# A change to a kernel

A Trainium2 kernel in raw Bass. Each change is traced through the code before it is run; then its result is given, and at the end why.

## The inputs

From the reference program:

~~~python
kernel_name = 'mk_gnn_resnorm_d4_gnn_r32_c984d5'
~~~

The reference program's inputs, by name, type and shape:

~~~text
x: float32 [3125, 32]
src: int32 [100000]
dst: int32 [100000]
edge_type_86: int32 [100000]
L0_gnn_weight: float32 [16, 32, 32]
L0_gnn_w_comp: float32 [86, 16]
L0_gnn_self_loop_weight: float32 [32, 32]
L0_gnn_A1_w: float32 [32, 32]
L0_gnn_A1_b: float32 [32]
L0_gnn_A2_w: float32 [32, 32]
L0_gnn_A2_b: float32 [32]
L0_gnn_rel_emb: float32 [86, 32]
L2_gnn_attn_w: float32 [64]
~~~

## The kernel

This version passes the check below. Parts that the changes do not touch are left out, as marked.

~~~python
from contextlib import ExitStack
from math import sqrt
import concourse.bass as bass
from concourse import mybir
F32, I32 = mybir.dt.float32, mybir.dt.int32
I8, BF16, F16, FP8, U8 = mybir.dt.int8, mybir.dt.bfloat16, mybir.dt.float16, mybir.dt.float8e4, mybir.dt.uint8
ALU, ACT, AX = mybir.AluOpType, mybir.ActivationFunctionType, mybir.AxisListType
P = 128
NODES, FEAT = 3125, 32
BLOCKS = -(-NODES // P)
NODES_PAD = BLOCKS * P
EDGES = 100000
TILES = -(-EDGES // P)
RELS, BASES = 86, 16
ROW = 64
BANK = 512
# ... lines 17 to 22 left out
EDGE_COLS = 4
EDGES_PAD = TILES * P
SLOTS = 4
GROUPS = -(-TILES // SLOTS)
WINDOW = SLOTS * P
GROUPED = GROUPS * WINDOW
PAGE = 20
STARTS = (0, 1, 5, 9)
WIDTH = 11
HOTS = WIDTH + 1
PAIR_DSTS = (8, WIDTH, WIDTH, HOTS)
PAIRS = PAGE * BLOCKS
LINE = 7
# ... lines 36 to 52 stand in the diff
SIDE = RELS + PAGE
PROJ = 2 * FEAT + SCORED
PROJ_AT, PROJ_PER_BANK = 100, 5
# ... lines 56 to 58 left out
PARTS = 2 * FEAT + 1
PART_SCALE = 128.0
SET = 4
SETS = -(-BLOCKS // SET)
SUM_AT = 72
SOFT = FEAT + 1
SOFT_SCALE = 8192.0
SOFT_PER_BANK = 7
# ... lines 67 to 69 left out
DEGREES_BEFORE = (5, 15, 16)
SRC_NORM_MAX, DST_NORM_MAX = 0.945, 100.0
SUM_BANKS = 8 - SET
EARLY = 5 * SET
# ... lines 74 to 79 stand in the diff
    def __init__(self, eng, sem):
        self.eng, self.sem, self.count, self.loops = eng, sem, 0, []
# ... lines 82 to 86 left out
    def link(self, instruction):
        self.step(instruction)
        self.wait()
# ... lines 90 to 100 left out
class Carver:
    def __init__(self, whole, words):
        self.whole, self.words, self.at = whole, words, 0
    def cut(self, cols, dt=F32, n=P, n0=0):
        size = {F32: 4, I32: 4, BF16: 2, F16: 2, FP8: 1, U8: 1}[dt]
        words = -(-cols * size // 4)
        ap = self.whole[n0:n0 + n, self.at:self.at + words]
# ... lines 108 to 114 stand in the diff
        def sb(name, shape, dt=F32):
# ... lines 116 to 121 stand in the diff
        agg_table = nc.dram_tensor("agg_table", [NODES_PAD, FEAT], F32, kind="Internal").ap()
        line_table = nc.dram_tensor("line_table", [2, GROUPED], BF16, kind="Internal").ap()
        rel_table = nc.dram_tensor("rel_table", [RELS, REL_ROW], F32, kind="Internal").ap()
# ... lines 125 to 128 left out
        work = sb("work", [P, BLOCKS, FEAT])
# ... lines 130 to 148 left out
        hot_no = sb("hot_no", [P, HOTS], BF16)
        side_no = sb("side_no", [P, 2])
# ... lines 151 to 163 left out
        last_no, last_src = old.cut(BLOCKS, I32), old.cut(BLOCKS, I32)
        zeros = old.cut(BANK)
# ... lines 166 to 172 stand in the diff
        base_t = stay.cut(GROUPS + 1, I32)
# ... lines 174 to 179 stand in the diff
        xT = prep.cut(NODES_PAD, n=FEAT + 1)
        dst_t, next_t = [prep.cut(GROUPS * SLOTS, I32).rearrange("p (g k) -> p g k", k=SLOTS) for _ in range(2)]
        block_of = prep.cut(GROUPS * SLOTS, I32).rearrange("p (g k) -> p g k", k=SLOTS)
        bad_words = prep.cut(GROUPS * SLOTS)
        bad = bad_words.rearrange("p (g k) -> p g k", k=SLOTS)
        row_of = bad_words.bitcast(I32).rearrange("p (g k) -> p g k", k=SLOTS)
# ... lines 186 to 191 stand in the diff
        rel_rest = prep.cut(REL_COLS, n=RELS)
        norm_parts = prep.cut(2 * FEAT + 4, n=1)
        sweep = Carver(arena, ARENA)
        sweep.at = stay.at
# ... lines 196 to 200 left out
        pair_hot = sweep.cut(2 * SLOTS * HOTS * BLOCKS, BF16).rearrange("p (h k v) -> p h k v", h=2, k=SLOTS)
        row_hot = sweep.cut(2 * SLOTS * P, BF16).rearrange("p (h k v) -> p h k v", h=2, k=SLOTS)
        mixed = sweep.cut(2 * SLOTS * HOTS * MIXES).rearrange("p (h k d m) -> p h k d m", h=2, k=SLOTS, d=HOTS)
        sumsT = sweep.cut(2 * BATCH * PAGE * MIXES).rearrange("p (h d m) -> p h d m", h=2, m=MIXES)
        squares = sweep.cut(PAIRS, BF16)
        page_fp8 = sweep.cut(PAGES * PAIRS, FP8)
# ... lines 207 to 215 stand in the diff
        restart = dense.cut(BLOCKS * FEAT).rearrange("p (b f) -> p b f", b=BLOCKS)
        keep, unscale = dense.cut(BLOCKS), dense.cut(BLOCKS)
        counted = dense.cut(NODES, BF16)
# ... lines 219 to 241 left out
        ps = ctx.enter_context(nc.psum_tensor("ps", [P, 8 * BANK], F32))
        def ps_block(b, cols, n=P, first_bank=0):
            at = first_bank * BANK + b * ROW
            return ps[0:n, at:at + cols]
        def ps_blocks(cols, b0, b1, n=P):
# ... lines 247 to 268 left out
        gathered = [sem(f"gathered_{u}") for u in range(AHEAD)]
# ... lines 270 to 275 left out
        squared, counts_copied = sem("squared"), sem("counts_copied")
        score_ready, weight_ready = sem("score_ready"), sem("weight_ready")
# ... lines 278 to 283 stand in the diff
        dense_steps = sem("dense_steps")
# ... lines 285 to 303 left out
        rows_in = [sem(f"rows_in_{p}") for p in range(6)]
# ... lines 305 to 311 left out
        lastT_out, lastT_ready, current_out = sem("lastT_out"), sem("lastT_ready"), sem("current_out")
# ... lines 313 to 324 stand in the diff
                if_sorted()
# ... lines 326 to 332 left out
        def _(sp):
# ... lines 334 to 340 stand in the diff
                     (rel_side[:, SCORED:REL_COLS], w_comp),
                     (wc[:], w_comp_t), (wb[:], weight), (sl[:], self_loop),
                     (attn[:], attn_w.to_broadcast([P, 2 * FEAT]))]
# ... lines 344 to 346 left out
            assert len(loads) == LOADS
            for dst, src in loads:
# ... lines 349 to 354 stand in the diff
            sp.dma_start(feat_table.rearrange("(b p) c -> p b c", p=P), rows[:]).then_inc(rows_stored, 16)
# ... lines 356 to 361 stand in the diff
                    sp.wait_ge(moved_copied, c + 1)
                    if g >= 1:
                        sp.wait_ge(rows_paged, 16 * g)
                    sp.dma_start(agg_table[bass.ds(base, PAGE), :], agg_rows[n * PAGE:(n + 1) * PAGE, c % ROW_PAGES, :])\
                      .then_inc(rows_paged, 16)
                for g in range(GROUPS):
# ... lines 368 to 377 left out
                        sp.wait_ge(fetched, g - SIDES + 1)
# ... lines 379 to 386 stand in the diff
                sp.dma_start(agg[:, 0:BLOCKS - 1, 0:FEAT], agg_table[0:(BLOCKS - 1) * P, :].rearrange("(b p) f -> p b f", p=P))\
# ... lines 388 to 394 left out
            def run_general():
# ... lines 396 to 398 left out
                def load_tiles(base):
                    with sp.Fori(0, TILES) as t:
                        sp.wait_ge(tile_done, t + (base + 1))
                        sp.dma_start(edge[:], edges[bass.ds(t * P, P), :]).then_inc(edge_in, 16)
# ... lines 403 to 420 left out
        def _(pool):
# ... lines 422 to 432 left out
            def gather(to, table, index, done):
                pool.indirect_dma_start(to, None, table, bass.IndirectOffsetOnAxis(ap=index, axis=0)).then_inc(done, 16)
# ... lines 435 to 441 stand in the diff
                gather_group(g)
            def run_sweep():
                for g in range(AHEAD, GROUPS):
                    pool.wait_ge(mixed_used, g - AHEAD + 1)
# ... lines 446 to 450 left out
            def run_general():
# ... lines 452 to 476 left out
                with pool.Fori(0, STEPS) as s:
# ... lines 478 to 481 left out
                    pool.sem_clear(rows_in[P_PROP])
# ... lines 483 to 486 left out
        def _(pe):
            pe.wait_ge(inputs_loaded, 16 * LOADS)
            pe.wait_ge(constants_made, CONSTANTS)
            for b in range(BLOCKS):
                mm = nc.tensor.matmul(ps[0:FEAT, b * P:(b + 1) * P], x[:, b, :], ident[:], start=True, stop=True)
                if b % 4 == 3 or b == BLOCKS - 1:
                    mm.then_inc(xT_out, 1)
# ... lines 494 to 498 left out
            for b in range(BLOCKS):
                if b % 4 == 0:
                    pe.wait_ge(xT_ready, b // 4 + 1)
                mm = nc.tensor.matmul(ps[:, proj_at(b):proj_at(b) + PROJ], xT[:, b * P:(b + 1) * P], a12[:],
                                      start=True, stop=True)
                if b % PROJ_PER_BANK == PROJ_PER_BANK - 1:
                    mm.then_inc(projected, 1)
# ... lines 506 to 508 left out
            def run_sweep():
                pe.wait_ge(sweep_cleared, 1)
                def fetch(g):
# ... lines 512 to 516 left out
                    for k in range(SLOTS):
                        at = FETCHED + g % 2 * BANK + k * REL_COLS
                        e = g % LINE * WINDOW + k * P
                        for j in range(3):
                            mm = nc.tensor.matmul(ps[:, at:at + REL_COLS], lines[:, c % 2, e:e + P], side[:, g % SIDES, j, :],
                                                  start=(j == 0), stop=(j == 2))
                    mm.then_inc(fetched, 1)
                def clear(at, cols):
                    nc.tensor.matmul(ps[:, at:at + cols], nothing[:, 0:P], nothing[:, 0:cols], start=True, stop=False)
                def count(g):
                    pe.wait_ge(pairs_ready, g + 1)
                    pe.wait_ge(row_hot_ready, g + 1)
                    at, h = COUNTS + g % 2 * BANK, g % 2
                    for k in range(SLOTS):
                        first, n = STARTS[k] * BLOCKS, min(PAIR_DSTS[k], WIDTH) * BLOCKS
                        mm = nc.tensor.matmul(ps[:, at + first:at + first + n], row_hot[:, h, k, :], pair_hot[:, h, k, 0:n],
                                              start=False, stop=(k == SLOTS - 1))
                    if g + 1 < GROUPS:
                        if g >= 1:
                            pe.wait_ge(counts_copied, g)
                        to = COUNTS + (g + 1) % 2 * BANK
                        clear(to, PAIRS)
                        mm = nc.tensor.matmul(ps[:, to:to + BLOCKS], row_hot[:, h, SLOTS - 1, :],
                                              pair_hot[:, h, SLOTS - 1, WIDTH * BLOCKS:HOTS * BLOCKS], start=False, stop=False)
                    mm.then_inc(pairs_used, 1)
                def sum_mixed(g):
                    pe.wait_ge(mixed_ready, g + 1)
                    at, h, u = MIXED + g % 2 * BANK, g % 2, g % AHEAD
                    for q in range(SLOTS):
                        first = STARTS[q] * MIXES
                        mm = nc.tensor.matmul(ps[q * FEAT:(q + 1) * FEAT, at + first:at + first + WIDTH * MIXES],
                                              xp[:, u, q, 0:FEAT], mixed[:, h, q, 0:WIDTH, :].rearrange("p d m -> p (d m)"),
                                              start=False, stop=True, tile_position=(0, q * FEAT))
                    if g + 1 < GROUPS:
                        if g >= 1:
                            pe.wait_ge(sumsT_copied, g)
                        to = MIXED + (g + 1) % 2 * BANK
                        clear(to, PAGE * MIXES)
                        q = SLOTS - 1
# ... lines 556 to 561 stand in the diff
                    for m in range(MIXES):
                        mm = nc.tensor.matmul(ps[0:BATCH * PAGE, MOVED:MOVED + FEAT], sumsT[:, c % 2, :, m], mix[:, m, :],
                                              start=(m == 0), stop=(m == MIXES - 1))
                    mm.then_inc(moved_out, 1)
                clear(COUNTS, PAIRS)
                clear(MIXED, PAGE * MIXES)
                fetch(0)
                count(0)
                for g in range(GROUPS):
# ... lines 571 to 576 stand in the diff
                times_bases(BATCHES - 1)
                pe.wait_ge(flags_counted, 1)
                nc.tensor.matmul(ps[:, SMALL:SMALL + 1], ones[:], flag_parts[:, 0:1], start=True, stop=True)\
                  .then_inc(flags_summed, 1)
            def run_dense():
                def neighbour_sum(before, half, cols):
                    for n in range(SETS):
# ... lines 584 to 587 left out
                        for first, last in spans:
                            for j in blocks:
                                at = sum_at(n, j % SET)
                                for b in range(first, last):
                                    if n == 0 and j == 0 and b % SET == 0:
                                        pe.wait_ge(parts_ready, before + (b // SET + 1))
                                    mm = nc.tensor.matmul(ps[:, at:at + cols], adj[:, b, j * P:(j + 1) * P],
                                                          parts[:, half, b, 0:cols],
                                                          start=(b == 0), stop=(b == BLOCKS - 1))
                        mm.then_inc(set_summed, 1)
                neighbour_sum(0, 1, PARTS)
                pe.wait_ge(s_dst_ready, 1)
                for b in range(BLOCKS):
                    mm = nc.tensor.matmul(ps[:, b * P:(b + 1) * P], s_dst[:, b:b + 1].to_broadcast([P, P]), ident[:],
                                          start=True, stop=True)
                    if b % 4 == 3 or b == BLOCKS - 1:
                        mm.then_inc(score_row_out, 1)
# ... lines 605 to 610 left out
                for b in range(BLOCKS):
# ... lines 612 to 615 left out
                    for j in range(BLOCKS):
                        for h in range(2):
                            mm = nc.tensor.matmul(ps[0:rows_of(j), soft_at(j):soft_at(j) + 2 * SOFT],
                                                  above[:, b % MASKS, j * P:j * P + rows_of(j)],
                                                  soft_parts[:, b, h].rearrange("p e c -> p (e c)"), start=False, stop=False)
                    mm.then_inc(above_used, 1)
                for at in SOFT_BANKS:
                    mm = nc.tensor.matmul(ps[:, at:at + SOFT_PER_BANK * 2 * SOFT], zero_row[0:1, 0:P], zero_row[0:1, :],
                                          start=False, stop=True)
                mm.then_inc(soft_summed, 1)
                for s in range(STEPS):
                    neighbour_sum((s + 1) * SETS, s % 2, 2 * FEAT)
            def run_general():
                for c in range(FEAT * FEAT // BANK):
                    mm = nc.tensor.matmul(ps[0:RELS, c * BANK:(c + 1) * BANK], wc[:], wb[:, c * BANK:(c + 1) * BANK],
                                          start=True, stop=True)
                mm.then_inc(relations_out, 1)
                pe.sem_inc(tile_done, 1)
                def edge_sums(p, tile):
# ... lines 635 to 637 left out
                    with pe.Fori(0, TILES) as t:
# ... lines 639 to 642 left out
                        mm.then_inc(tile_done, 1)
                    for c, w in CHUNKS:
                        mm = nc.tensor.matmul(ps[0:cols, c:c + w], zeros[:, 0:cols], zeros[:, 0:w], start=False, stop=True)
                    mm.then_inc(sums_out, 1)
                def to_nodes(p, nth):
# ... lines 648 to 652 left out
                    mm.then_inc(nodes_out, 1)
                def top_to_nodes(nth):
# ... lines 655 to 659 left out
                    mm.then_inc(top_out, 1)
                for p in range(P_PROP):
# ... lines 662 to 665 left out
                    if p == P_REL:
# ... lines 667 to 669 left out
                        for b in range(BLOCKS):
                            mm = nc.tensor.matmul(ps[0:FEAT, b * P:(b + 1) * P], last_row[:, b, 0:FEAT], ident[:],
                                                  start=True, stop=True)
                        mm.then_inc(lastT_out, 1)
                        pe.wait_ge(lastT_ready, 1)
                        for b in range(BLOCKS):
                            mm = nc.tensor.matmul(ps_block(b, FEAT), lastT[:, b * P:(b + 1) * P], sl[:],
                                                  start=True, stop=True)
                        mm.then_inc(current_out, 1)
# ... lines 679 to 686 left out
        def _(act):
# ... lines 688 to 691 left out
            a.copy(rel_side[:, 0:SCORED], ps[0:RELS, SMALL + 64:SMALL + 64 + SCORED]).then_inc(small_copied, 1)
            a.copy(rows[:, :, 0:FEAT], x[:])
            for nth, c in enumerate(range(0, NODES_PAD, BANK)):
                w = min(BANK, NODES_PAD - c)
                act.wait_ge(xT_out, nth + 1)
                a.copy(xT[0:FEAT, c:c + w], ps[0:FEAT, c:c + w]).then_inc(xT_ready, 1)
# ... lines 698 to 701 left out
            for n in range(BLOCKS // PROJ_PER_BANK):
                own = slice(n * PROJ_PER_BANK, (n + 1) * PROJ_PER_BANK)
# ... lines 704 to 706 left out
            def run_sweep():
# ... lines 708 to 718 left out
                def copy_counts(g):
                    act.wait_ge(pairs_used, g + 1)
                    at = COUNTS + g % 2 * BANK
                    a.activation(squares, ps[:, at:at + PAIRS], ACT.Square, accum_out=square_sums[:, g:g + 1])\
                     .then_inc(squared, 1)
                    if g >= PAGES:
                        act.wait_ge(pages_moved, g - PAGES + 1)
                    a.activation(pages[:, g % PAGES], ps[:, at:at + PAIRS].rearrange("p (d b) -> p b d", d=PAGE), ACT.Copy,
                                 saturate=False).then_inc(counts_copied, 1)
                    act.wait_ge(squared, g + 1)
                def copy_sums(g):
                    act.wait_ge(mixed_used, g + 1)
                    c, n = g // BATCH, g % BATCH
                    if n == 0 and c >= 2:
                        act.wait_ge(moved_out, c - 1)
                    at = MIXED + g % 2 * BANK
                    a.copy(sumsT[:, c % 2, n * PAGE:(n + 1) * PAGE, :].rearrange("p d m -> p (d m)"),
                           ps[:, at:at + PAGE * MIXES]).then_inc(sumsT_copied, 1)
                def copy_moved(c):
                    act.wait_ge(moved_out, c + 1)
                    if c >= ROW_PAGES:
                        act.wait_ge(rows_paged, 16 * BATCH * (c - ROW_PAGES + 1))
                    a.copy(agg_rows[:, c % ROW_PAGES, :], ps[0:BATCH * PAGE, MOVED:MOVED + FEAT]).then_inc(moved_copied, 1)
                def move_page(g):
                    base = act.value_load(base_t[0:1, g:g + 1], min_val=0, max_val=NODES_PAD - PAGE)
                    act.wait_ge(counts_copied, g + 1)
                    if g >= 1:
                        act.wait_ge(pages_moved, g)
                    a.activation(adj_bytes[:, :, bass.ds(base, PAGE)], page_bytes[:, g % PAGES], ACT.Copy)\
# ... lines 748 to 750 left out
                for g in range(GROUPS):
# ... lines 752 to 754 left out
                    if g + 2 < GROUPS:
                        make_rows(g + 2)
                    copy_counts(g)
                    if g >= 1:
                        copy_sums(g - 1)
                    if g % BATCH == 2 and g > BATCH:
                        copy_moved(g // BATCH - 1)
                    if g >= DELAY:
                        move_page(g - DELAY)
                copy_sums(GROUPS - 1)
                for g in range(GROUPS - DELAY, GROUPS):
                    move_page(g)
                copy_moved(BATCHES - 1)
            def run_dense():
# ... lines 769 to 777 left out
                first, second, third = DEGREES_BEFORE
# ... lines 779 to 783 left out
                for c, (at, w) in enumerate(CHUNKS):
                    act.wait_ge(score_row_out, c + 1)
                    a.copy(score_row[:, at:at + w], ps[:, at:at + w]).then_inc(score_row_copied, 1)
# ... lines 787 to 792 left out
                a.copy(soft_parts[:, :, 0].rearrange("p b e c -> p e b c"), scaled).then_inc(high_ready, 1)
# ... lines 794 to 809 left out
            def run_general():
# ... lines 811 to 818 left out
                with act.Fori(0, TILES) as t:
                    act.wait_ge(score_out, t + (TILES + 1))
# ... lines 821 to 832 left out
        def _(dve):
# ... lines 834 to 847 left out
            def split(link, whole, rest, to):
                link(v.tensor_copy(to[0], whole))
                link(v.tensor_tensor(rest, whole, to[0], ALU.subtract))
                link(v.tensor_copy(to[1], rest))
                link(v.tensor_tensor(to[2], rest, to[1], ALU.subtract))
# ... lines 853 to 859 left out
            dve.wait_ge(edges_loaded, 16 * EDGE_LOADS)
            link(v.tensor_copy(line_parts[:, 0, :], rel_line))
            of_group = [LINE_ROWS, LINE_GROUPS, WINDOW]
            by_group = dst_line.rearrange("p (g e) -> p g e", g=LINE_GROUPS)
# ... lines 864 to 869 stand in the diff
                                            op0=ALU.add, op1=ALU.subtract))
            link(v.tensor_tensor(carried, dst_t[:, :, SLOTS - 1], next_base, ALU.is_equal))
# ... lines 872 to 895 left out
            by_slot = src_t.rearrange("p (g k) -> p g k", k=SLOTS)
            dve.wait_ge(src_loaded, 16)
            link(v.tensor_scalar(block_of, by_slot, 7, None, ALU.logical_shift_right))
            link(v.tensor_scalar(row_of, by_slot, P - 1, None, ALU.bitwise_and))
# ... lines 900 to 908 stand in the diff
            split(link, q_whole, q_rest, [q_parts[:, :, j, 0:SCORED] for j in range(3)])
# ... lines 910 to 922 left out
            link(v.tensor_copy(flags[0:1, 0:1], wide[:, 0:1]))
# ... lines 924 to 929 stand in the diff
                chain = Chain(dve, sweep_steps)
                link, step = chain.link, chain.step
                hot_no_ps, next_no_ps = [ps[:, HOT_NO_AT + n * HOTS:HOT_NO_AT + (n + 1) * HOTS] for n in range(2)]
                link(v.tensor_copy(hot_no_ps, hot_no[:]))
# ... lines 934 to 939 stand in the diff
                    c = g // LINE
                    if g % LINE == 0:
                        dve.wait_ge(line_in[c % 2], 32 * (c // 2 + 1))
                    own = lines[:, c % 2, g % LINE * WINDOW:(g % LINE + 1) * WINDOW]
                    v.tensor_scalar(own, own, side_no[0:SIDE, 1:2], None, ALU.is_equal).then_inc(lines_ready, 1)
# ... lines 945 to 961 left out
                def fetched_of(g):
                    at = FETCHED + g % 2 * BANK
# ... lines 964 to 974 stand in the diff
                        dve.wait_ge(mixed_used, g - 1)
                    n = [P, SLOTS, HOTS]
# ... lines 977 to 983 left out
                    v.tensor_tensor(mixed[:, g % 2, :, :, 0:BASES],
                                    fetched_of(g)[:, :, SCORED:REL_COLS].unsqueeze(2).to_broadcast(n),
                                    weighted.unsqueeze(3).to_broadcast(n), ALU.mult).then_inc(mixed_ready, 1)
# ... lines 987 to 990 left out
                for g in range(GROUPS):
# ... lines 992 to 994 left out
                    if g + LINE_AHEAD < GROUPS:
# ... lines 996 to 1002 stand in the diff
                dve.sem_inc(flags_counted, 1)
# ... lines 1004 to 1006 left out
            def run_dense():
# ... lines 1008 to 1023 left out
                HIGH, LOW, COUNT = slice(0, FEAT), slice(FEAT, 2 * FEAT), slice(2 * FEAT, PARTS)
# ... lines 1025 to 1086 left out
                for b in range(BLOCKS):
                    if b >= MASKS:
                        dve.wait_ge(above_used, b - MASKS + 1)
                    if b in BY_SCALAR:
                        n = BY_SCALAR.index(b)
                        dve.wait_ge(scalar_masks, n + 1)
                        v.scalar_tensor_tensor(out=above_words[:, b % MASKS, 0:words], in0=mask_words[:, 2 + n % 2, 0:words],
                                               scalar=all_but_lowest, in1=adj_ints[:, b, 0:words],
                                               op0=ALU.bitwise_and, op1=ALU.bitwise_and).then_inc(above_ready, 1)
                    else:
# ... lines 1097 to 1101 left out
                        v.tensor_tensor(above_words[:, b % MASKS, 0:words], mask_words[:, n % 2, 0:words],
                                        adj_ints[:, b, 0:words], ALU.bitwise_and).then_inc(above_ready, 1)
# ... lines 1104 to 1158 left out
            def run_general():
# ... lines 1160 to 1200 left out
                with dve.Fori(0, TILES) as t:
                    chain.enter(t, TILES, 12)
                    dve.wait_ge(rows_in[P_REL], t * 48 + 48)
# ... lines 1204 to 1244 left out
                def value_tiles(p):
                    with dve.Fori(0, TILES) as t:
                        chain.enter(t, TILES, 3)
                        dve.wait_ge(rows_in[p], t * 16 + 16)
# ... lines 1249 to 1269 left out
                with dve.Fori(0, TILES) as t:
                    chain.enter(t, TILES, 6)
                    dve.wait_ge(rows_in[P_MAX], t * 32 + 32)
# ... lines 1273 to 1282 left out
                with dve.Fori(0, TILES) as t:
                    chain.enter(t, TILES, 7)
                    dve.wait_ge(rows_in[P_SOFT], t * 32 + 32)
# ... lines 1286 to 1289 left out
                    dve.wait_ge(weight_out, t + (TILES + 1))
# ... lines 1291 to 1344 left out
def kernel(**inputs):
# ... lines 1346 to 1349 left out
    x_pad = np.zeros((NODES_PAD, FEAT), x.dtype)
    x_pad[:NODES] = x
    edges = np.zeros((EDGES_PAD, EDGE_COLS), np.int32)
# ... lines 1353 to 1355 left out
    grouped = np.zeros((GROUPED, 3), np.int32)
    grouped[:, 0:2] = NOWHERE
    grouped[:EDGES] = edges[:EDGES, 0:3]
    after = np.full((GROUPED,), NOWHERE, np.int32)
    after[:-1] = grouped[1:, 1]
    bases = np.full((P, GROUPS + 1), NOWHERE, np.int32)
# ... lines 1362 to 1365 left out
        return np.concatenate([np.asarray(inputs[w]).T, np.asarray(inputs[b])[None]], 0)
# ... lines 1367 to 1372 stand in the diff
        "weight": np.asarray(inputs["L0_gnn_weight"]).reshape(BASES, FEAT * FEAT),
# ... lines 1374 to 1385 left out
    gnn(nc, out=out, **aps)
    r = run_bass_kernel_spmd(nc, [arrays], core_ids=[0])
    return r.results[0]["out"][:NODES]
~~~

## The check

Each version is built for the chip and then run in the instruction-level simulator with its race detector on. The run must end, and the outputs must be finite and agree with the reference within bounds. A version can fail by a data race, a semaphore race, a deadlock, NaN or inf, wrong values, a read of memory that it has not written, or a refusal by the build. The simulator fills memory that was never written with NaN and refuses most reads of bytes that still belong to an earlier tile.

## Change 1, to the kernel above

~~~diff
--- before.py
+++ after.py
@@ -36,17 +36,22 @@
 LINES = GROUPS // LINE
 BATCH = 4
 BATCHES = GROUPS // BATCH
-AHEAD = 21
+AHEAD = 14
 SIDES = 14
 PAGES = 8
 DELAY = 2
 ROW_PAGES = 6
 STORE_DELAY = SIDES + 10
+SRC_LINE_DELAY = 6
 LINE_AHEAD = 4
 LINE_ROWS = 98
 LINE_GROUPS = GROUPS // LINE_ROWS
 NOWHERE = NODES_PAD - 1
-ROWS_BY_SCALAR = 1
+ROWS_BY_SCALAR = 2
+PICK_EVERY, PICKS = 3, 2
+LOW, HIGHS = 4, 7
+LOW_BITS = 9
+SRC_LINES = 2
 MIXES = BASES + 1
 SCORED = FEAT + 1
 REL_COLS = SCORED + BASES
@@ -74,6 +79,8 @@
 P_REL, P_SUM, P_MAX, P_SOFT, P_OUTDEG, P_PROP = range(6)
 ROWS_GATHERED = {P_REL: 3, P_SUM: 1, P_MAX: 2, P_SOFT: 2, P_OUTDEG: 0, P_PROP: 1}
 SUM_COLS = {P_REL: FEAT, P_SUM: FEAT + 1, P_SOFT: FEAT + 1, P_OUTDEG: 1, P_PROP: FEAT}
+PICKED = [g for g in range(PICK_EVERY, GROUPS, PICK_EVERY) if (g + 1) * SLOTS <= TILES]
+assert LOW * P == 1 << LOW_BITS and LOW * HIGHS >= BLOCKS
 def rows_of(b):
     return min(P, NODES - b * P)
 class Chain:
@@ -108,7 +115,7 @@
         self.at += words
         assert self.at <= self.words, (self.at, self.words)
         return (ap if dt == F32 else ap.bitcast(dt))[:, 0:cols]
-def gnn(nc, x_pad, edges, src_cols, dst_cols, next_cols, bases, dst_rows_in, rel_rows_in, a1_rows, a2_rows, rel_emb_cols,
+def gnn(nc, x_pad, edges, src_cols, dst_cols, next_cols, bases, src_rows_in, dst_rows_in, rel_rows_in, a1_rows, a2_rows, rel_emb_cols,
          weight, w_comp, w_comp_t, self_loop, a1_t, a2_t, rel_emb, attn_w, out):
     ctx = ExitStack()
     with ctx:
@@ -116,6 +123,7 @@
             return ctx.enter_context(nc.sbuf_tensor(name, shape, dt))
         def sem(name):
             return ctx.enter_context(nc.semaphore(name))
+        src_table = nc.dram_tensor("src_table", [GROUPS, LOW * PICKS * P], F16, kind="Internal").ap()
         feat_table = nc.dram_tensor("feat_table", [NODES_PAD, ROW], F32, kind="Internal").ap()
         dst_table = nc.dram_tensor("dst_table", [NODES_PAD, FEAT], F32, kind="Internal").ap()
         dst_parts = nc.dram_tensor("dst_parts", [NODES_PAD, 3 * REL_COLS], BF16, kind="Internal").ap()
@@ -166,7 +174,7 @@
         edge, src_row, dst_row = old.cut(EDGE_COLS, I32), old.cut(ROW), old.cut(FEAT)
         score_g, edge_no, val = old.cut(4), old.cut(1), old.cut(FEAT + 1)
         start_g = old.cut(BLOCKS * FEAT).rearrange("p (b f) -> p b f", b=BLOCKS)
-        ARENA = 21650
+        ARENA = 22400
         arena = sb("arena", [P, ARENA])
         stay = Carver(arena, ARENA)
         src_t = stay.cut(GROUPS * SLOTS, I32)
@@ -174,6 +182,7 @@
         row_f, pair_of, dst_off, last_off_1 = [stay.cut(GROUPS * SLOTS).rearrange("p (g k) -> p g k", k=SLOTS)
                                             for _ in range(4)]
         xp = stay.cut(AHEAD * SLOTS * SCORED).rearrange("p (u k c) -> p u k c", u=AHEAD, k=SLOTS)
+        high_hot = stay.cut(len(PICKED) * PICKS * HIGHS, BF16).rearrange("p (n s h) -> p n s h", n=len(PICKED), s=PICKS)
         side = stay.cut(SIDES * 3 * REL_COLS, BF16, n=SIDE).rearrange("p (u j c) -> p u j c", u=SIDES, j=3)
         prep = Carver(arena, ARENA)
         prep.at = stay.at
@@ -186,6 +195,9 @@
         carried = prep.cut(GROUPS)
         rel_line, dst_line = [prep.cut(LINE_GROUPS * WINDOW, I32, n=LINE_ROWS) for _ in range(2)]
         line_parts = prep.cut(2 * LINE_GROUPS * WINDOW, BF16, n=LINE_ROWS).rearrange("p (j e) -> p j e", j=2)
+        src_line = prep.cut(LINE_GROUPS * PICKS * P, I32, n=LINE_ROWS).rearrange("p (g e) -> p g e", g=LINE_GROUPS)
+        src_line_parts = prep.cut(LINE_GROUPS * LOW * PICKS * P, F16, n=LINE_ROWS)\
+            .rearrange("p (g j e) -> p g j e", g=LINE_GROUPS, j=LOW)
         q_whole, q_rest = [prep.cut(BLOCKS * SCORED).rearrange("p (b c) -> p b c", b=BLOCKS) for _ in range(2)]
         q_parts = prep.cut(BLOCKS * 3 * REL_COLS, BF16).rearrange("p (b j c) -> p b j c", b=BLOCKS, j=3)
         rel_parts = prep.cut(3 * REL_COLS, BF16, n=RELS).rearrange("p (j c) -> p j c", j=3)
@@ -207,9 +219,15 @@
         pages = page_fp8.rearrange("p (u b d) -> p u b d", u=PAGES, d=PAGE)
         page_bytes = page_fp8.bitcast(U8).rearrange("p (u b d) -> p u b d", u=PAGES, d=PAGE)
         agg_rows = sweep.cut(ROW_PAGES * FEAT, n=BATCH * PAGE).rearrange("p (h f) -> p h f", f=FEAT)
+        src_lines = sweep.cut(SRC_LINES * LOW * PICKS * P, F16)
+        src_hot = src_lines.bitcast(BF16).rearrange("p (h j e) -> p h j e", h=SRC_LINES, j=LOW)
+        src_lines = src_lines.rearrange("p (h e) -> p h e", h=SRC_LINES)
+        x_parts = sweep.cut(3 * BLOCKS * FEAT, BF16).rearrange("p (j b f) -> p j b f", j=3, b=BLOCKS)
+        picked = sweep.cut(PICKS * HIGHS * FEAT).rearrange("p (s h f) -> p s h f", s=PICKS, h=HIGHS)
         nothing = sweep.cut(BANK, BF16, n=1)
         square_sums = sweep.cut(GROUPS)
-        HOT_NO_AT = 7 * BANK + 256
+        PICKED_AT = 7 * BANK
+        HOT_NO_AT = 7 * BANK + 480
         COUNTS, FETCHED, MIXED, MOVED, SMALL = [bank * BANK for bank in (0, 2, 4, 6, 7)]
         dense = Carver(arena, ARENA)
         parts = dense.cut(2 * BLOCKS * (PARTS + 1), F16).rearrange("p (s b c) -> p s b c", s=2, b=BLOCKS)
@@ -278,6 +296,9 @@
         mixed_ready, mixed_used, sumsT_copied = sem("mixed_ready"), sem("mixed_used"), sem("sumsT_copied")
         moved_out, moved_copied, pages_moved = sem("moved_out"), sem("moved_copied"), sem("pages_moved")
         rows_paged, agg_loaded = sem("rows_paged"), sem("agg_loaded")
+        src_lines_made, src_lines_stored = sem("src_lines_made"), sem("src_lines_stored")
+        src_line_in = [sem(f"src_line_in_{h}") for h in range(SRC_LINES)]
+        src_hot_ready, picks_out, picks_read = sem("src_hot_ready"), sem("picks_out"), sem("picks_read")
         sweep_cleared = sem("sweep_cleared")
         sweep_steps = sem("sweep_steps")
         flags_counted, flags_summed = sem("flags_counted"), sem("flags_summed")
@@ -313,12 +334,14 @@
         root_in, root_out = sem("root_in"), sem("root_out")
         result_ready, stored = sem("result_ready"), sem("stored")
         LOADS = 19
-        EDGE_LOADS = 5
+        EDGE_LOADS = 6
         CONSTANTS = 6
         serial = {p: p * TILES for p in range(6)}
         summed = [p for p in range(6) if p != P_MAX]
         nth_sum = {p: n + 1 for n, p in enumerate(summed)}
         TABLES = {P_REL: 2, P_SUM: 3, P_MAX: 5, P_SOFT: 6, P_OUTDEG: 6, P_PROP: 7}
+        def gathered_tiles(g):
+            return min(SLOTS - PICKS if g in PICKED else SLOTS, TILES - g * SLOTS)
         def either(eng, if_sorted, if_counted, otherwise):
             eng.wait_ge(flag_ready, 1)
             with eng.If(eng.value_load(flags[0:1, 0:1], min_val=0, max_val=1) == 0):
@@ -334,7 +357,8 @@
             sp.dma_start(src_t, src_cols).then_inc(src_loaded, 16)
             for to, of in ((dst_t, dst_cols.rearrange("p (g k) -> p g k", k=SLOTS)),
                            (next_t, next_cols.rearrange("p (g k) -> p g k", k=SLOTS)), (base_t, bases),
-                           (dst_line, dst_rows_in), (rel_line, rel_rows_in)):
+                           (dst_line, dst_rows_in), (rel_line, rel_rows_in),
+                           (src_line, src_rows_in.rearrange("p (g e) -> p g e", g=LINE_GROUPS)[:, :, WINDOW - PICKS * P:])):
                 sp.dma_start(to, of).then_inc(edges_loaded, 16)
             loads = [(x[:], x_pad.rearrange("(b p) f -> p b f", p=P)), (a12[:, 0:FEAT], a1_t), (a12[:, FEAT:2 * FEAT], a2_t),
                      (a1_n[:], a1_rows), (a2_n[:], a2_rows), (rel_emb_t[:], rel_emb_cols),
@@ -349,6 +373,9 @@
                 sp.dma_start(dst, src).then_inc(inputs_loaded, 16)
             sp.wait_ge(lines_made, 1)
             sp.dma_start(line_table.rearrange("j (p e) -> p j e", p=LINE_ROWS), line_parts).then_inc(lines_stored, 16)
+            sp.wait_ge(src_lines_made, 1)
+            sp.dma_start(src_table.rearrange("(p g) (j e) -> p g j e", p=LINE_ROWS, j=LOW), src_line_parts)\
+              .then_inc(src_lines_stored, 16)
             sp.wait_ge(parts_split, 1)
             sp.dma_start(dst_parts.rearrange("(b p) (j c) -> p b j c", p=P, j=3), q_parts).then_inc(parts_stored, 16)
             sp.wait_ge(rows_made, 1)
@@ -356,6 +383,13 @@
             def run_sweep():
                 sp.wait_ge(lines_stored, 16)
                 sp.wait_ge(parts_stored, 16)
+                sp.wait_ge(src_lines_stored, 16)
+                def load_src_line(g):
+                    n = PICKED.index(g)
+                    if n >= SRC_LINES:
+                        sp.wait_ge(picks_out, n - SRC_LINES + 1)
+                    sp.dma_start(src_lines[:, n % SRC_LINES, :], src_table[g:g + 1, :].to_broadcast([P, LOW * PICKS * P]))\
+                      .then_inc(src_line_in[n % SRC_LINES], 16)
                 def store_rows(g):
                     c, n = g // BATCH, g % BATCH
                     base = sp.value_load(base_t[0:1, g:g + 1], min_val=0, max_val=NODES_PAD - PAGE)
@@ -379,8 +413,13 @@
                     base = sp.value_load(base_t[0:1, g:g + 1], min_val=0, max_val=NODES_PAD - PAGE)
                     sp.dma_start(side[RELS:SIDE, g % SIDES].rearrange("d j c -> d (j c)"),
                                  dst_parts[bass.ds(base, PAGE), :]).then_inc(side_in[g % SIDES], 16)
+                    if g - SRC_LINE_DELAY in PICKED:
+                        load_src_line(g - SRC_LINE_DELAY)
                     if g >= STORE_DELAY:
                         store_rows(g - STORE_DELAY)
+                for g in range(GROUPS - SRC_LINE_DELAY, GROUPS):
+                    if g in PICKED:
+                        load_src_line(g)
                 for g in range(GROUPS - STORE_DELAY, GROUPS):
                     store_rows(g)
                 sp.wait_ge(rows_paged, 16 * GROUPS)
@@ -435,7 +474,7 @@
             def hold():
                 pool.sem_inc(turns, 1)
             def gather_group(g):
-                for t in range(g * SLOTS, min((g + 1) * SLOTS, TILES)):
+                for t in range(g * SLOTS, g * SLOTS + gathered_tiles(g)):
                     gather(xp[:, g % AHEAD, t % SLOTS, 0:FEAT], x_pad, src_t[:, t:t + 1], gathered[g % AHEAD])
             pool.wait_ge(src_loaded, 16)
             for g in range(AHEAD):
@@ -556,6 +595,20 @@
                         mm = nc.tensor.matmul(ps[q * FEAT:(q + 1) * FEAT, to:to + MIXES], xp[:, u, q, 0:FEAT],
                                               mixed[:, h, q, WIDTH, :], start=False, stop=False, tile_position=(0, q * FEAT))
                     mm.then_inc(mixed_used, 1)
+                def pick(g):
+                    n = PICKED.index(g)
+                    pe.wait_ge(src_hot_ready, n + 1)
+                    if n >= 1:
+                        pe.wait_ge(picks_read, n)
+                    for k in range(PICKS):
+                        for low in range(LOW):
+                            rows_in = x_parts[:, :, low::LOW, :]
+                            at, cols = PICKED_AT + k * HIGHS * FEAT, len(range(low, BLOCKS, LOW)) * FEAT
+                            for j in range(3):
+                                mm = nc.tensor.matmul(ps[:, at:at + cols], src_hot[:, n % SRC_LINES, low, k * P:(k + 1) * P],
+                                                      rows_in[:, j], start=(low == 0 and j == 0),
+                                                      stop=(low == LOW - 1 and j == 2))
+                    mm.then_inc(picks_out, 1)
                 def times_bases(c):
                     pe.wait_ge(sumsT_copied, (c + 1) * BATCH)
                     pe.wait_ge(moved_copied, c)
@@ -571,6 +624,8 @@
                     if g + 1 < GROUPS:
                         fetch(g + 1)
                         count(g + 1)
+                    if g + 2 in PICKED:
+                        pick(g + 2)
                     sum_mixed(g)
                     if g % BATCH == 1 and g > BATCH:
                         times_bases(g // BATCH - 1)
@@ -864,6 +919,10 @@
             link(v.tensor_tensor(line_parts[:, 1, :].rearrange("p (g e) -> p g e", g=LINE_GROUPS), by_group,
                                  by_group[:, :, 0:1].to_broadcast(of_group), ALU.subtract))
             dve.sem_inc(lines_made, 1)
+            link(v.tensor_scalar(src_line, src_line, (1 << LOW_BITS) - 1, None, ALU.bitwise_and))
+            for low in range(LOW):
+                link(v.tensor_scalar(src_line_parts[:, :, low, :], src_line, float(low * P), None, ALU.subtract))
+            dve.sem_inc(src_lines_made, 1)
             own_base, next_base = base_t[:, 0:GROUPS], base_t[:, 1:GROUPS + 1]
             for k in range(SLOTS):
                 link(v.scalar_tensor_tensor(out=dst_off[:, :, k], in0=dst_t[:, :, k], scalar=-float(STARTS[k]), in1=own_base,
@@ -900,9 +959,14 @@
             link(v.tensor_copy(row_f, row_of))
             link(v.scalar_tensor_tensor(out=pair_of, in0=dst_off, scalar=float(BLOCKS), in1=block_of,
                                         op0=ALU.mult, op1=ALU.add))
+            link(v.tensor_scalar(block_of, by_slot, LOW_BITS, None, ALU.logical_shift_right))
             link(v.tensor_tensor(last_off_1, dst_t, next_t, ALU.not_equal))
             link(v.scalar_tensor_tensor(out=last_off_1, in0=dst_off, scalar=1.0, in1=last_off_1, op0=ALU.add, op1=ALU.mult))
             dve.wait_ge(constants_made, CONSTANTS)
+            n = [P, len(PICKED), PICKS, HIGHS]
+            high_of = block_of[:, PICKED[0]:PICKED[-1] + 1:PICK_EVERY, SLOTS - PICKS:]
+            link(v.tensor_tensor(high_hot, hot_no[:, 0:HIGHS].unsqueeze(1).unsqueeze(1).to_broadcast(n),
+                                 high_of.unsqueeze(3).to_broadcast(n), ALU.is_equal))
             link(v.tensor_scalar(side_no[:, 1:2], side_no[:, 0:1], float(RELS), float(RELS), ALU.is_ge, ALU.mult))
             link(v.tensor_tensor(side_no[:, 1:2], side_no[:, 0:1], side_no[:, 1:2], ALU.subtract))
             dve.wait_ge(q_made, 1)
@@ -924,6 +988,7 @@
             link(v.tensor_copy(flags[0:1, 1:2], wide[:, 0:1]))
             dve.wait_ge(rows_made, 1)
             dve.wait_ge(lines_stored, 16)
+            dve.wait_ge(src_lines_stored, 16)
             dve.wait_ge(parts_stored, 16)
             dve.sem_inc(flag_ready, 1)
             def run_sweep():
@@ -934,6 +999,7 @@
                 link(v.tensor_scalar(next_no_ps, hot_no[:], 1.0, None, ALU.add))
                 link(v.memset(nothing, 0.0))
                 link(v.memset(square_sums, 0.0))
+                split(link, x[:], work[:], [x_parts[:, j] for j in range(3)])
                 link(v.memset(adj_bytes[:, :, NODES - PAGE:ADJ_COLS], 0))
                 dve.sem_inc(sweep_cleared, 1)
                 def make_line(g):
@@ -964,11 +1030,25 @@
                     return ps[:, at:at + SLOTS * REL_COLS].rearrange("p (k c) -> p k c", k=SLOTS)
                 def score_edges(g):
                     dve.wait_ge(fetched, g + 1)
-                    tiles = min((g + 1) * SLOTS, TILES) - g * SLOTS
-                    earlier = sum(min((n + 1) * SLOTS, TILES) - n * SLOTS for n in range(g % AHEAD, g, AHEAD))
-                    dve.wait_ge(gathered[g % AHEAD], 16 * (earlier + tiles))
+                    dve.wait_ge(gathered[g % AHEAD], 16 * sum(gathered_tiles(n) for n in range(g % AHEAD, g + 1, AHEAD)))
                     link(v.tensor_tensor(product, fetched_of(g)[:, :, 0:SCORED], xp[:, g % AHEAD], ALU.mult))
                     v.tensor_reduce(score[:, g % 2, :], product, AX.X, ALU.add).then_inc(score_ready, 1)
+                def make_src_hot(g):
+                    n = PICKED.index(g)
+                    dve.wait_ge(src_line_in[n % SRC_LINES], 16 * (n // SRC_LINES + 1))
+                    v.tensor_scalar(src_hot[:, n % SRC_LINES].rearrange("p j e -> p (j e)"), src_lines[:, n % SRC_LINES],
+                                    side_no[:, 0:1], None, ALU.is_equal).then_inc(src_hot_ready, 1)
+                def select_picks(g):
+                    n = PICKED.index(g)
+                    dve.wait_ge(picks_out, n + 1)
+                    if g >= AHEAD:
+                        dve.wait_ge(mixed_used, g - AHEAD + 1)
+                    own = ps[:, PICKED_AT:PICKED_AT + PICKS * HIGHS * FEAT].rearrange("p (s h f) -> p s h f", s=PICKS, h=HIGHS)
+                    link(v.tensor_tensor(picked, own, high_hot[:, n].unsqueeze(3).to_broadcast([P, PICKS, HIGHS, FEAT]),
+                                         ALU.mult))
+                    dve.sem_inc(picks_read, 1)
+                    link(v.tensor_reduce(xp[:, g % AHEAD, SLOTS - PICKS:, 0:FEAT], picked.rearrange("p s h f -> p s f h"),
+                                         AX.X, ALU.add))
                 def make_mixed(g):
                     own_hot = dst_hot[:, g // LINE % 2, g % LINE]
                     if g >= 2:
@@ -996,7 +1076,11 @@
                         make_line(g + LINE_AHEAD)
                     if g % LINE == 3 and g // LINE + 1 < LINES:
                         make_dst_hot(g // LINE + 1)
+                    if g + 3 in PICKED:
+                        make_src_hot(g + 3)
                     make_mixed(g)
+                    if g + 1 in PICKED:
+                        select_picks(g + 1)
                 dve.wait_ge(pages_moved, GROUPS)
                 link(v.tensor_reduce(flag_parts[:, 1:2], square_sums, AX.X, ALU.max))
                 link(v.tensor_scalar(flag_parts[:, 0:1], flag_parts[:, 1:2], float(ADJ_MAX ** 2), None, ALU.is_gt))
@@ -1367,6 +1451,7 @@
     arrays = {
         "x_pad": x_pad, "edges": edges,
         "src_cols": columns(grouped[:, 0]), "dst_cols": columns(grouped[:, 1]), "next_cols": columns(after), "bases": bases,
+        "src_rows_in": grouped[:, 0].reshape(LINE_ROWS, -1),
         "dst_rows_in": grouped[:, 1].reshape(LINE_ROWS, -1), "rel_rows_in": grouped[:, 2].reshape(LINE_ROWS, -1),
         "a1_rows": with_bias("L0_gnn_A1_w", "L0_gnn_A1_b").T, "a2_rows": with_bias("L0_gnn_A2_w", "L0_gnn_A2_b").T,
         "rel_emb_cols": np.asarray(inputs["L0_gnn_rel_emb"]).T,
~~~

### Trace

1. Hunks in order.
- Constants: AHEAD 21→14, ROWS_BY_SCALAR 1→2, and new PICK_EVERY, PICKS, LOW, HIGHS, LOW_BITS, SRC_LINES and SRC_LINE_DELAY. PICKED lists groups.
- New input `src_rows_in`, new DRAM `src_table`.
- Arena 21650→22400 words. `high_hot` joins stay; `src_line` and `src_line_parts` join prep; `src_lines`/`src_hot`, `x_parts` and `picked` join sweep.
- PICKED_AT is bank 7 column 0; HOT_NO_AT moves from column 256 to 480 of bank 7.
- Seven new semaphores; EDGE_LOADS 5→6; `gathered_tiles`.
- SP: sixth edge load, store of `src_table`, `load_src_line`.
- Pool: fewer gathers in picked groups.
- PE: `pick`.
- DVE: src line parts, `high_hot`, the `x_parts` split, `make_src_hot`, `select_picks`, new gathered sum.
- Host: the new array.

2. Constants. TILES=782, GROUPS=196, LINE_GROUPS=2. PICKED is 3,6,…,192, 64 entries, since 195 fails (196*4 > 782). LOW*P = 512 = 1<<9 and 4*7 = 28 ≥ 25, so both asserts hold. The semaphore count is unchanged: seven `gathered_{u}` leave, and made, stored, two line_in, hot_ready, picks_out and picks_read arrive.

3. Does the arena hold? Each column counts 4 bytes. Stay: src_t 784, base_t 197, four of 784 = 3136, xp 14*4*33 = 1848, high_hot 896 bf16 = 448, side 1029; total 7442. Prep: xT 3200, three of 784 = 2352, bad_words 784, carried 196, two lines 2048, line_parts 1024, src_line 512, src_line_parts 1024, q_whole and q_rest 1650, q_parts 1838, then 74+49+68; total 14819. The sum is 22261 words, 89,044 bytes of 89,600. It fits by 139 words. Sweep's printed cuts give 10630, so 18072 with stay; 4328 words remain for the cuts left out at 196-200, whose total cannot be formed. Two line buffers of 7*512 bf16 would take 3584 of them.

4. Edge loads: the tuple now has dst_t, next_t, base_t, dst_line, rel_line, src_line, which is six, matching EDGE_LOADS. `[:, :, WINDOW - PICKS * P:]` gives [98,2,256], the shape of `src_line`, and selects slots 2 and 3. Group 2p+g sits in row p, and `src_table.rearrange("(p g) (j e) -> p g j e"` uses the same order.

5. Values: `src_line & 511` minus low*128 lies in -384..511, exact in F16. `is_equal` against `side_no[:, 0:1]`, the partition number as its other use with RELS implies, makes the row one-hot for block residue low. The in-place F16 to BF16 write covers identical 2-byte positions, so no element is overwritten before its own read.

6. `high_hot`: `block_of` is rewritten as src>>9 only after pair_of has consumed src>>7 through `link`. The slice 3:193:3 has 64 entries, matching len(PICKED). `constants_made` is waited for before `hot_no` is read. Three free dims match the depth that `mixed` uses.

7. `pick(3)`: low=0 writes 7 blocks, 224 columns; low 1..3 write 192. Only low=0,j=0 has start. All 224 columns are written before `select_picks` multiplies them. k=1 starts at 224 and ends at 448, below 480. Its start clears the bits of the whole bank, but slot 0 is already complete and only bits, not data, are cleared. hot_no data at 480..504 therefore survives. The moving operand is [P,7,32] against a flat 224-column output; element counts agree, and no printed line tells whether the builder wants equal ranks.

8. Arithmetic: block = 4*high+low, and strided block number i is high=i, so the selected column matches. `split` gives three bf16 parts, whose sum keeps nearly fp32 accuracy; `work` is the scratch, and `link` waits after each step. `sweep_cleared` follows the split and PE waits for it. Closed.

9. Line ring: load n waits `picks_out >= n-1`, so pick n-2 has finished with the slot. There is one semaphore per slot, and DVE waits 16*(n//2+1); at most one load is in flight per slot, as the Trainium skill's DMA page asks.

10. Can SP deadlock? Group q's line is issued at SP trip q+6; q=3 at trip 9, before any SIDES wait. For q=15, trip 21: the printed wait is fetched ≥ 21-14+1 = 8, while DVE needs the line at trip 12. PE fetches group 13 at its trip 12, from work DVE did earlier. If the hidden line refill asked fetched ≥ 14, that would still be reachable, since pick(15) comes later at PE trip 13. store_rows at trip q+5 concerns group q-19, whose copy_moved is at ACT trip q-13 or earlier. Last: 192 is loaded after the loop, in the 190..195 tail, and used by DVE trip 189. The stores inside the loop reach 195-24 = 171, so SP reaches the tail. No cycle.

11. Pick/select order: DVE trip q-3 makes the hot, PE trip q-2 picks, DVE trip q-1 selects. `picks_read >= n` protects the bank from the next pick. PE trip q-2 needs count(q-1) and earlier mixed work, neither of which depends on select(q). No cycle among printed waits.

12. xp WAR: `mixed_used, g - AHEAD + 1` covers sum_mixed(g-14). Gathers into slots 2,3 for group g-14 were awaited by score_edges(g-14). Pool's refill waits the same mixed_used. Gather counts sum `gathered_tiles` up to g inclusive; group 195 counts 2. Closed. Score_edges' call stands in lines 992-994, left out; the select precedes trip g+1.

13. Prep/sweep overlap: DVE waits `src_lines_stored` before flag_ready, and SP waits it too, so the source of the store is free before x_parts or src_lines are written.

14. Bank 7: does DVE read hot_no while PE picks? Readers of `hot_no_ps` and `next_no_ps` are in lines left out. If make_dst_hot reads them, DVE trip 10 (10%7==3) and pick(12) at PE trip 10 are ordered by no printed wait. The bytes are disjoint (0..448 against 480..504), but the Trainium skill's PSUM page puts the hazard at bank × quadrant. Previously only the end-of-sweep SMALL matmul touched that bank during the sweep. This stays open: the reading line is not printed.

15. Weighing: counts, shapes, slots and values close. The riskiest printed new access, the xp write in `select_picks`, closes at its `mixed_used` wait. Bank 7 sharing is the leading possible fault, a bank conflict, but no printed read proves it. The forecast leans narrowly to a pass.

Verdict before the run: it passes the check (chance of passing: 56 in 100).

### Result

The version failed with a data race.

~~~text
PsumBankConflict: PSUM bank conflict (core 0): PE WRITE(ps) and the earlier DVE READ(ps) both use PSUM bank 7, partitions 0-31, and nothing orders them: the earlier instruction is DVE instruction #111 and engine PE is only synchronized with DVE instructions through #109.
Prior Instruction I-33372 : DVE TensorTensor out=[dt.float32@arena_set+14102:[[22400, 128], [17, 48]]] in=[dt.float32@ps_set+4076:[[4096, 128], [0, 4], [1, 12]], dt.float32@arena_set+3337:[[22400, 128], [1, 4], [0, 12]]] op=AluOpType.is_equal 
Current Instruction I-9148 :  PE Matmult wait:S[src_hot_ready]>=1 out=[dt.float32@ps_set+3584:[[4096, 128], [1, 224]]] in=[dt.bfloat16@arena_set+40176:[[44800, 128], [128, 7], [1, 32]], dt.bfloat16@arena_set+38128:[[44800, 128], [1, 128]]] start_tensor_calc=True stop_tensor_calc=False tile_size=(128, 128) tile_position=(0, 0) 
~~~

## Trying a fix

Step 14 found it: DVE's read at word 4076, `next_no_ps` (3584 + 480 + 12), shares bank 7 with PE's pick at 3584, and PE knows DVE only through #109, not #111. Every bank has PE writes in the sweep, so both number rows belong in SBUF.

~~~diff
--- before.py
+++ after.py
@@ -184,4 +184,5 @@
         xp = stay.cut(AHEAD * SLOTS * SCORED).rearrange("p (u k c) -> p u k c", u=AHEAD, k=SLOTS)
         high_hot = stay.cut(len(PICKED) * PICKS * HIGHS, BF16).rearrange("p (n s h) -> p n s h", n=len(PICKED), s=PICKS)
+        hot_no_ps, next_no_ps = [stay.cut(HOTS) for _ in range(2)]
         side = stay.cut(SIDES * 3 * REL_COLS, BF16, n=SIDE).rearrange("p (u j c) -> p u j c", u=SIDES, j=3)
         prep = Carver(arena, ARENA)
@@ -995,5 +996,4 @@
                 chain = Chain(dve, sweep_steps)
                 link, step = chain.link, chain.step
-                hot_no_ps, next_no_ps = [ps[:, HOT_NO_AT + n * HOTS:HOT_NO_AT + (n + 1) * HOTS] for n in range(2)]
                 link(v.tensor_copy(hot_no_ps, hot_no[:]))
                 link(v.tensor_scalar(next_no_ps, hot_no[:], 1.0, None, ALU.add))
~~~

Bank 7 keeps only the picks, ordered both ways by `picks_out` and `picks_read`, and the final sum. The 24 words raise prep's end from 22261 to 22285; sweep, whose `x_parts` the message puts at word 20088, ends at 22212. Both fit in 22400, and the rows in `stay` overlie no prep data. Left-out readers should take F32 SBUF rows of the same shape. Later picks, value bounds and other hidden accesses remain the risk, so a pass is likely, not sure. Chance of passing: 77 in 100.

The patched version passed the check.

The run confirms that bank 7 was the fault and that the left-out readers, a guess until then, accept SBUF rows; the patched version was not run on a chip. The patch cures the fault without adding a wait and gives up only the number rows' place in PSUM; `HOT_NO_AT` stays behind, unused in the printed lines. "Bank 7 keeps only the picks" holds for the sweep: before it, ACT reads `SMALL + 64` there.

## Why change 1 failed

Disjoint columns do not separate two engines: the rule, stated by the message and the Trainium skill's PSUM page, goes by bank and quadrant. Before the change, the one printed matmul into bank 7 in `run_sweep` was the final SMALL sum, behind `flags_counted`.

A chip is exposed too: that page measured `PSUM_COLLISION` and wrong reads when such accesses overlap. This kernel on a chip: not run.

The trace in hindsight. Step 14 found the bank, the hazard rule and the missing wait, then stopped at "This stays open", and step 15 turned that into a narrow pass with "no printed read proves it". The judgement in step 15 is the error. `hot_no_ps` and `next_no_ps` are local to `run_sweep` and written into PSUM there, so a read in the sweep was to be presumed. Picks recur every third group from PE trip 1, and `pick` waits only on `src_hot_ready` and `picks_read`, neither of which covers the DVE work after `make_src_hot`. By the waits of `pick` alone, a per-group DVE read in that work is unordered with it. PE's earlier waits, such as `pairs_ready` in `count`, may cover some of that work, but the message shows that they do not reach DVE instruction #111. The printed `make_mixed` fills only `0:BASES` of `MIXES` columns, which hints at another write in it.

Step 14 guessed `make_dst_hot` at trip 10. The message points to group 1: `last_off_1` starts at arena word 784+197+3*784 = 3333, four words below the second input, and the output step 17 is `MIXES`, so the reader is very likely `make_mixed(1)`. Step 7 closed bank 7 on surviving data alone. Step 14's "Previously only the end-of-sweep SMALL matmul touched that bank during the sweep" holds, in the printed lines, for PE alone: the original's `HOT_NO_AT` lay in bank 7 too, and DVE wrote both rows there.

To carry over. When a change puts a new matmul output into a PSUM bank that another engine reads or writes, check for every trip that a wait orders the two wherever they share bank and quadrant, since disjoint columns do not separate them; a value placed in PSUM for a loop should be presumed read in that loop.
